# A change to a kernel

A Trainium2 kernel in raw Bass. Each change is traced through the code before it is run; then its result is given, and at the end why.

## The inputs

From the reference program:

~~~python
kernel_name = 'mk_perceiver_d1_seqx_r4_063c63'
~~~

The reference program's inputs, by name, type and shape:

~~~text
x: float32 [4, 256, 256]
ctx_1024: float32 [4, 4096, 256]
mask_BxS2_bf0: bool [4, 4096]
L0_xattn_Wq: float32 [256, 256]
L0_xattn_bq: float32 [256]
L0_xattn_Wkv: float32 [256, 512]
L0_xattn_bkv: float32 [512]
L0_xattn_Wout: float32 [256, 256]
L0_xattn_bout: float32 [256]
L0_attn_Wq: float32 [256, 256]
L0_attn_Wk: float32 [256, 256]
L0_attn_Wv: float32 [256, 256]
L0_attn_Wo: float32 [256, 256]
L0_attn_W_gamma: float32 [16]
L0_attn_b_gamma: float32 [16]
L0_attn_W_lambda: float32 [16]
L0_attn_b_lambda: float32 [16]
L0_ffn_gate_w: float32 [8, 256]
L0_ffn_wg: float32 [8, 128, 256]
L0_ffn_wu: float32 [8, 128, 256]
L0_ffn_wd: float32 [8, 256, 128]
L0_ffn_sg: float32 [128, 256]
L0_ffn_su: float32 [128, 256]
L0_ffn_sd: float32 [256, 128]
~~~

## The kernel

This version passes the check below. Parts that the changes do not touch are left out, as marked.

~~~python
from contextlib import ExitStack
import concourse.bass as bass
import concourse.mybir as mybir
from concourse.bass import ds
F32 = mybir.dt.float32
F32R = mybir.dt.float32r
BF16 = mybir.dt.bfloat16
U8 = mybir.dt.uint8
ALU = mybir.AluOpType
ACT = mybir.ActivationFunctionType
AX = mybir.AxisListType
P = 128
B, T, D = 4, 256, 256
S = 4096
H, HD = 16, 16
NC = D // P
NQ = T // P
NT = B * NQ
CH = 512
NCH = S // CH
KT = S // P
ROWS = 6 * HD
UNITS = 8
TASKS = 16
HPB = 4
LEAD = 22
SCALE = HD ** -0.5
LN_EPS = 1e-5
NORM_EPS2 = 1e-24
E, F = 8, 128
WEIGHTS_LOADED = 12 * 16
KEY_STATS = 10
K_PARTS = (0, 0, 0, 1, 1, 2)
Q_PARTS = (2, 1, 0, 1, 0, 0)
CTXT = 4
LAG = 3
HALF = S // 2
LAST = S - CH
FIRST = list(range(8)) + list(range(16, 22)) + list(range(8, 16))
EARLY_TASKS = {5: [(0, 1), (1, 2), (2, 3), (3, 4), (4, 5)], 6: [(5, 6), (6, 7), (7, 8), (8, 9), (9, 10)],
               7: [(10, 11), (11, 12), (12, 13), (13, 14)], 9: [(), (14, 17), (17, 20)], 10: [(), (), (20, 22)]}
SECOND, THIRD = 14, 20
ROW_LOADS = (1 + 6) * 16
FIRST_LOADS = ROW_LOADS + 6 * 16
LOADS = 12 * 16
SPLIT_PASSES = [(w, t, c) for c in range(NC) for w, t in ((0, 0), (0, 1), (1, 0))]
def build(nc, x, ctx_, mask, Wq, bq, Wkv, bkv, Wout, bout, Aq, Ak, Av, Ao, W_g, b_g, W_l, b_l,
          gate_w, wg, wu, wd, sg, su, sd, out):
    with ExitStack() as top:
        sems = {}
        def sem(name):
            if name not in sems:
                sems[name] = top.enter_context(nc.semaphore(name))
            return sems[name]
        def sb(name, shape, dt=F32, scope=top):
            return scope.enter_context(nc.sbuf_tensor(name, shape, dt))
        ps = top.enter_context(nc.psum_tensor("ps", [P, 8, 512], F32))
        rho_dram = nc.dram_tensor("rho_scratch", [B, H, T], F32)
        x_sb = sb("x_sb", [P, NT, D])
        on = sb("on", [P, NT, D])
        ident = sb("ident", [P, P])
        identb = sb("identb", [P, P], BF16)
        stats = sb("stats", [P, NT, 6])
        mv = sb("mv", [P, NT, 2])
        veps = sb("veps", [P, NT])
        rstd = sb("rstd", [P, NT])
        newt = sb("newt", [P, NT])
        mhalf = sb("mhalf", [P, NT])
        head_row = sb("head_row", [P, P // HD])
        gl_bc = sb("gl_bc", [P, 4, H])
        wout_sb = sb("wout_sb", [P, NC, D])
        loop = ExitStack()
        wq_sb = sb("wq_sb", [P, NC, D], scope=loop)
        wkv = [sb(f"wkv_{n}", [P, NC, 2 * D], F32R, scope=loop) for n in ("high", "low")]
        bq_col = sb("bq_col", [P, 2], scope=loop)
        bk_col = sb("bk_col", [P, 2], scope=loop)
        bv_bc = sb("bv_bc", [P, D], scope=loop)
        mrow = sb("mrow", [KT, B, P], BF16, scope=loop)
        qp = sb("qp", [P, 2, 3, B * T], BF16, scope=loop)
# ... lines 80 to 102 left out
        bout_bc = sb("bout_bc", [P, D], scope=setup)
        wkv_sb = sb("wkv_sb", [P, NC, 2 * D], scope=setup)
        setup.close()
        kp = sb("kp", [P, 2, 3, S], BF16, scope=loop)
# ... lines 107 to 152 left out
        K_LOADED = 3 * LOADS + LOADS // 2
        def early_range(c, place):
            at = EARLY_TASKS.get(c, [])
            return range(*at[place]) if place < len(at) and at[place] else range(0)
        def context_parts(c):
            return ctxT[c % CTXT], ctxT_low[c % CTXT]
        def value_bank(c, pair):
            return (0 if c == NCH - 1 else 4) + pair
        block = top.enter_context(nc.Block())
        NCK = 2 * NCH
        @block.sync
        def _(sp):
            sp.dma_start(x_sb[:, :, :], x.rearrange("b (q p) d -> p (b q) d", p=P)).then_inc(sem("x_loaded"), 16)
            loads = [
                (wq_sb[:, :, :], Wq.rearrange("(c p) n -> p c n", p=P)),
                (wkv_sb[:, :, :], Wkv.rearrange("(c p) n -> p c n", p=P)),
                (wout_sb[:, :, :], Wout.rearrange("(c p) n -> p c n", p=P)),
                (bq_col[:, :], bq.rearrange("(g p) -> p g", p=P)),
                (bk_col[:, :], bkv[0:D].rearrange("(g p) -> p g", p=P)),
                (bv_bc[:, :], bkv[D:2 * D].partition_broadcast(P)),
                (bout_bc[:, :], bout.partition_broadcast(P)),
                (mask_u8[:, :, :], mask.rearrange("b (c k) -> c b k", k=P)),
            ] + [(gl_bc[:, i, :], w.partition_broadcast(P)) for i, w in enumerate((W_g, b_g, W_l, b_l))]
            for dst, src in loads:
                sp.dma_start(dst, src, allow_slow_non_contiguous=dst.shape[-1] == 2).then_inc(sem("weights_loaded"), 16)
            assert len(loads) * 16 == WEIGHTS_LOADED
            ctx_v = ctx_.rearrange("b (c t p) d -> p (b c) t d", p=P, t=4)
            with sp.Fori(0, B) as b:
                def key_rows(h, lo, hi, done):
                    slot, g, p0 = h % 4, h // 8, HD * (h % 8)
                    for r, part in enumerate(K_PARTS):
                        sp.dma_start(kslot[slot][r * HD:(r + 1) * HD, lo:hi], kp[p0:p0 + HD, g, part, lo:hi]).then_inc(done, 16)
                def query_rows(h, done):
                    slot, g, p0 = h % 4, h // 8, HD * (h % 8)
                    for r, part in enumerate(Q_PARTS):
                        sp.dma_start(qslot[slot][r * HD:(r + 1) * HD, :], qp[p0:p0 + HD, g, part, ds(b * T, T)]).then_inc(done, 16)
                def load_values(h):
                    if h < 2:
                        sp.wait_ge(sem("v_evacuated"), b * NCK + NCK)
                    else:
                        sp.wait_ge(sem("pv_done"), b * (H * UNITS) + (h - 1) * UNITS + 2)
                    sp.dma_start(vslot[h % 2][:, :, :], vall[:, h, :, :]).then_inc(sem(f"v_loaded{h % 2}"), 16)
                for c in range(NCH):
                    sp.wait_ge(sem("ctx_transposed"), b * NCH + (c + 1))
                    sp.dma_start(ctx_raw[c % 2][:, :, :], ctx_v[:, ds(b * NCH + c, 1), :, :].rearrange(
                        "p o t d -> p (o t) d")).then_inc(sem(f"ctx_loaded{c % 2}"), 16)
                    if 2 <= c < 6:
                        h = c - 2
                        sp.wait_ge(sem("mask_ready"), 1)
                        sp.dma_start(kslot[h][96:97, :].rearrange("o (c k) -> o c k", k=P),
                                     mrow[:, ds(b, 1), :].rearrange("c o k -> c (o k)")).then_inc(sem(f"k_first{h}"), 16)
                        query_rows(h, sem(f"k_first{h}"))
                    if c == 6:
                        sp.wait_ge(sem("k_low"), b * NCK + NCK // 2)
                        key_rows(0, 0, HALF, sem("k_first0"))
                key_rows(1, 0, HALF, sem("k_first1"))
                sp.wait_ge(sem("k_low"), b * NCK + (NCK - 2))
                key_rows(0, HALF, LAST, sem("k_second"))
                sp.wait_ge(sem("k_low"), b * NCK + NCK)
                key_rows(0, LAST, S, sem("k_loaded0"))
                key_rows(1, HALF, S, sem("k_loaded1"))
                load_values(0)
                load_values(1)
                for h in range(2, 4):
                    key_rows(h, 0, S, sem(f"k_loaded{h}"))
                for t in range(1, H - 1):
                    if t + 3 < H:
                        h = t + 3
                        sp.wait_ge(sem("s2_done"), b * (H * UNITS) + (h - 3) * UNITS)
                        key_rows(h, 0, S, sem(f"k_loaded{h % 4}"))
                        query_rows(h, sem(f"k_loaded{h % 4}"))
                    load_values(t + 1)
            sp.wait_ge(sem("loop_done"), 1)
            for i, w in enumerate((Aq, Ak, Av, Ao)):
                sp.dma_start(araw[:, i, :, :], w.rearrange("(c p) n -> p c n", p=P)).then_inc(sem("a_loaded"), 16)
            sp.wait_ge(sem("rhoT_ready"), 1)
            for b in range(B):
                sp.dma_start(rho_dram[b].rearrange("h (q t) -> q h t", q=NQ),
                             rhoT[b * NQ * H:(b + 1) * NQ * H, :]).then_inc(sem("rho_stored"), 16)
            sp.wait_ge(sem("rho_stored"), B * 16)
            for b in range(B):
                if b >= 2:
                    sp.wait_ge(sem("scan_done"), 4 * (b - 1))
                for hg in range(4):
                    src = rho_dram[b, 4 * hg:4 * hg + 4, :]
                    dst = rows[b % 2][:, 4 * hg:4 * hg + 4, :]
                    sp.dma_start(dst[:, :, 0:T], src.partition_broadcast(P)).then_inc(sem(f"rows_loaded{hg}_{b % 2}"), 16)
                    sp.dma_start(dst[:, :, T:T + P], src[:, P:T].partition_broadcast(P)).then_inc(sem(f"rows_loaded{hg}_{b % 2}"), 16)
            sp.wait_ge(sem("x2_ready"), 4)
            sp.dma_start(g_raw[:, :], gate_w).then_inc(sem("gate_loaded"), 16)
            def load_expert(i, buf, g3, u3, d3):
                sp.wait_ge(sem("w_transposed"), i + 1)
                done = sem(f"w_loaded{buf}")
                sp.dma_start(wraw[buf][:, 0, :], g3).then_inc(done, 16)
                sp.dma_start(wraw[buf][:, 1, :], u3).then_inc(done, 16)
                sp.dma_start(wraw[buf][:, 2, :].rearrange("p (c f) -> p c f", c=NC),
                             d3.rearrange("(c p) f -> p c f", p=P)).then_inc(done, 16)
            with sp.Fori(0, E // 2) as e2:
                for k in range(2):
                    e = e2 * 2 + k
                    load_expert(e, k, wg[ds(e, 1), :, :].rearrange("o f d -> (o f) d"),
                                wu[ds(e, 1), :, :].rearrange("o f d -> (o f) d"),
                                wd[ds(e, 1), :, :].rearrange("o d f -> (o d) f"))
            load_expert(E, 0, sg, su, sd)
            out_v = out.rearrange("b (q p) d -> p (b q) d", p=P)
            for q in range(4):
                sp.wait_ge(sem("down_read"), E * NT + 2 + (2 * q + 2))
                sp.dma_start(out_v[:, 2 * q:2 * q + 2, :], x_sb[:, 2 * q:2 * q + 2, :]).then_inc(sem("out_stored"), 16)
            sp.wait_ge(sem("out_stored"), 64)
        @block.gpsimd
        def _(pool):
            pool.sem_inc(sem("mt_parts"), 8)
            pool.memset(ident[:, :], 0.0).then_inc(sem("pool_const"), 1)
            pool.memset(identb[:, :], 0.0).then_inc(sem("pool_const"), 1)
            pool.memset(mhalf[:, :], -0.5).then_inc(sem("pool_const"), 1)
            pool.memset(mt[:, :, :, :], 1.0).then_inc(sem("pool_const"), 1)
            pool.wait_ge(sem("pool_const"), 4)
            for m in (ident, identb):
                pool.affine_select(out=m[:, :], in_=m[:, :], compare_op=ALU.not_equal, fill=1.0, base=0, pattern=[[-1, P]],
                                   channel_multiplier=1).then_inc(sem("ident_ready"), 1)
            pool.wait_ge(sem("ident_ready"), 2)
            pool.memset(head_row[:, :], 1.0).then_inc(sem("head_row"), 1)
            for n, (sign, base) in enumerate(((1, 0), (-1, HD - 1))):
                pool.wait_ge(sem("head_row"), n + 1)
                pool.affine_select(out=head_row[:, :], in_=head_row[:, :], compare_op=ALU.is_ge, fill=0.0, base=base,
                                   pattern=[[-sign * HD, P // HD]], channel_multiplier=sign).then_inc(sem("head_row"), 1)
            pool.wait_ge(sem("head_row"), 3)
            for s in range(4):
                pool.memset(kslot[s][96:100, :], 1.0).then_inc(sem("slot_ones"), 1)
                pool.wait_ge(sem("slot_ones"), 2 * s + 1)
                pool.memset(qslot[s][96:100, :], 1.0).then_inc(sem("slot_ones"), 1)
                pool.wait_ge(sem("slot_ones"), 2 * s + 2)
            pool.memset(vall[:, :, :, HD], 1.0).then_inc(sem("slot_ones"), 1)
            def inverse_root(name):
                pool.wait_ge(sem(name + "_var"), 1)
                pool.tensor_tensor(rstd[:, :], veps[:, :], mhalf[:, :], ALU.pow).then_inc(sem(name + "_root"), 1)
            inverse_root("ln1")
            with pool.Fori(0, B) as b:
                def split_max(Hn, par):
                    pool.wait_ge(sem("nm_ready"), Hn + 3)
                    pool.wait_ge(sem("mt_transposed"), Hn + 1)
                    pool.sem_inc(sem("pool_past"), 1)
                    part = sem("mt_parts")
                    pool.tensor_copy(mt[:, par, :, 1], nm[:, par, :]).then_inc(part, 1)
                    pool.wait_ge(part, Hn * 4 + 9)
                    pool.tensor_tensor(nmr[:, :], nm[:, par, :], mt[:, par, :, 1], ALU.subtract).then_inc(part, 1)
                    pool.wait_ge(part, Hn * 4 + 10)
                    pool.sem_inc(sem("pool_past"), 1)
                    pool.tensor_copy(mt[:, par, :, 2], nmr[:, :]).then_inc(part, 1)
                    pool.wait_ge(part, Hn * 4 + 11)
                    pool.tensor_tensor(mt[:, par, :, 3], nmr[:, :], mt[:, par, :, 2], ALU.subtract).then_inc(part, 1)
                with pool.Fori(0, H // 2) as g:
                    for k in range(2):
                        split_max(b * H + (g * 2 + k), k)
            pool.wait_ge(sem("loop_done"), 1)
            pool.memset(starts[:, :, :], 0.0).then_inc(sem("starts0"), 1)
            pool.wait_ge(sem("starts0"), 1)
            for part, w in ((starts[:, :, 0:T], T), (starts[:, :, T:T + P], P)):
                pool.affine_select(out=part, in_=part, compare_op=ALU.not_equal, fill=1.0, base=0,
                                   pattern=[[0, HPB], [-1, w]], channel_multiplier=1).then_inc(sem("starts_ready"), 1)
            inverse_root("ln2")
            inverse_root("ln3")
            pool.wait_ge(sem("x2_ready"), 4)
            pool.memset(lower[:, :, :], 1.0).then_inc(sem("lower0"), 1)
            pool.wait_ge(sem("lower0"), 1)
            pool.affine_select(out=lower[:, :, :], in_=lower[:, :, :], compare_op=ALU.is_gt, fill=0.0, base=0,
                               pattern=[[1, E], [-1, E]], channel_multiplier=0).then_inc(sem("lower_ready"), 1)
        @block.tensor
        def _(pe):
            def transpose(dst, src, idt, **k):
                return pe.matmul(dst, src, idt, start=True, stop=True, is_transpose=True, **k)
            def transpose_all(name, src):
                if name == "on":
                    pe.wait_ge(sem("on_ready"), B)
                for c in range(NC):
                    for half in range(2):
                        for i in range(4):
                            t = half * 4 + i
                            if name != "on":
                                pe.wait_ge(sem(name + "_normed"), t + 1)
                            m = transpose(ps[:, 2 * c + half, i * P:(i + 1) * P], src[:, t, c * P:(c + 1) * P], ident[:, :])
                        m.then_inc(sem(name + "_turned"), 1)
            pe.sem_inc(sem("ctx_transposed"), 2)
            pe.sem_inc(sem("affinity"), 4)
            pe.sem_inc(sem("mixed"), 4)
            pe.sem_inc(sem("pv_done"), 2)
            pe.sem_inc(sem("accT_done"), 1)
            pe.sem_inc(sem("mt_transposed"), 2)
            pe.sem_inc(sem("w_transposed"), 2)
            pe.sem_inc(sem("down_done"), NT)
            pe.wait_ge(sem("ident_ready"), 2)
            transpose_all("ln1", sxn)
            pe.wait_ge(sem("ln1T_ready"), 4)
            pe.wait_ge(sem("weights_loaded"), WEIGHTS_LOADED)
            for g in range(2):
                for half in range(2):
                    i = 2 * g + half
                    for c in range(NC):
                        m = pe.matmul(ps[:, 4 + i, :], wq_sb[:, c, g * P:(g + 1) * P],
                                      sxnT[:, c, half * 512:(half + 1) * 512], start=c == 0, stop=c == NC - 1)
                    m.then_inc(sem("q_proj"), 1)
            pe.wait_ge(sem("q_low"), 4)
            pe.wait_ge(sem("acc_zero"), 1)
            pe.wait_ge(sem("wkv_low"), 1)
            with pe.Fori(0, B) as b:
                def turn(c):
                    pe.wait_ge(sem(f"ctx_loaded{c % 2}"), b * (8 * NCH) + 16 * (c // 2 + 1))
                    if c:
                        pe.wait_ge(sem("ctxT_lows"), b * NCH + c)
                    for dc in range(NC):
                        for t in range(4):
                            m = transpose(ps[:, dc, t * P:(t + 1) * P], ctx_raw[c % 2][:, t, dc * P:(dc + 1) * P], ident[:, :])
                    m.then_inc(sem("ctx_transposed"), 1)
                def project_keys(c):
                    pe.wait_ge(sem("ctxT_lows"), b * NCH + (c + 1))
                    for g in range(2):
                        if c:
                            pe.wait_ge(sem("k_rest"), b * NCK + (2 * c - 1 + g))
                        for n, (wi, ti, dc) in enumerate(SPLIT_PASSES):
                            m = pe.matmul(ps[:, 2 + g, :], wkv[wi][:, dc, g * P:(g + 1) * P], context_parts(c)[ti][:, dc, :],
                                          start=n == 0, stop=n == len(SPLIT_PASSES) - 1)
                        m.then_inc(sem("k_proj"), 1)
                        early_tasks(c, 3 + g)
                def project_values(c):
                    if c == NCH - 1:
                        pe.wait_ge(sem("ctxT_lows"), b * NCH + NCH)
                    for pair in range(2):
                        if c:
                            pe.wait_ge(sem("v_evacuated"), b * NCK + (2 * c - 1 + pair))
                        for j in range(2):
                            t = 2 * pair + j
                            for n, (wi, ti, dc) in enumerate(SPLIT_PASSES):
                                m = pe.matmul(ps[:, value_bank(c, pair), j * D:(j + 1) * D],
                                              context_parts(c)[ti][:, dc, t * P:(t + 1) * P], wkv[wi][:, dc, D:2 * D],
                                              start=n == 0, stop=n == len(SPLIT_PASSES) - 1)
                        m.then_inc(sem("v_proj"), 1)
                        early_tasks(c + LAG, 1 + pair)
                def max_product(H0, n, i, bank):
                    kc, qt = divmod(i % TASKS, NQ)
                    slot = (i // TASKS) % 4
                    pe.wait_ge(sem("max_read"), H0 * TASKS + (n + 1))
                    pe.matmul(ps[:, bank, :], qslot[slot][0:ROWS + 1, qt * P:(qt + 1) * P],
                              kslot[slot][0:ROWS + 1, kc * 512:(kc + 1) * 512], start=True, stop=True
                              ).then_inc(sem("s1_done"), 1)
                def first_tasks(lo, hi):
                    for n in range(lo, hi):
                        if n == 0:
                            pe.wait_ge(sem("slot_ones"), 9)
                            pe.wait_ge(sem("o_reduced"), b * H + 2)
                        if n in (0, 8):
                            pe.wait_ge(sem(f"k_first{n // 8}"), b * FIRST_LOADS + FIRST_LOADS)
                        if n == SECOND:
                            pe.wait_ge(sem("k_second"), b * (6 * 16) + 6 * 16)
                        if n == THIRD:
                            pe.wait_ge(sem("k_loaded0"), b * K_LOADED + LOADS // 2)
                        max_product(b * H, n, FIRST[n], 6 + n % 2)
                def early_tasks(c, place):
                    for n in early_range(c, place):
                        first_tasks(n, n + 1)
                turn(0)
                for c in range(NCH + LAG):
                    if c + 1 < NCH:
                        turn(c + 1)
                    early_tasks(c, 0)
                    if c >= LAG:
                        project_values(c - LAG)
                    if c < NCH:
                        project_keys(c)
                def max_task(H0, i, g0):
                    hh, k = divmod(i, TASKS)
                    slot, turns = hh % 4, hh // 4
                    if k == 0 or i == LEAD:
                        if slot >= 2:
                            pe.wait_ge(sem(f"k_first{slot}"), b * ROW_LOADS + ROW_LOADS)
                        pe.wait_ge(sem(f"k_loaded{slot}"), b * K_LOADED + (g0 * LOADS + LOADS * turns + LOADS // 2))
                    max_product(H0, i, i, 4 + i % 2)
                def turn_max(H0, hh):
                    pe.wait_ge(sem("mt_parts"), H0 * 4 + (4 * hh + 12))
                    pe.wait_ge(sem("o_reduced"), H0 + (hh + 1))
                    bank = ps[96:100, 6 + hh % 2, 0:P].bitcast(BF16)
                    for qt in range(NQ):
                        m = transpose(bank[:, qt * P:(qt + 1) * P], mt[:, hh % 2, qt, :], identb[:, :], tile_position=(0, 96))
                    m.then_inc(sem("mt_transposed"), 1)
                def steps(H0, g0, lo, hi, first=False, last=False):
                    for s in range(lo, hi):
                        hh, u = divmod(s, UNITS)
                        slot = hh % 4
# ... lines 440 to 463 left out
                def weigh(H0, g0, s):
                    hh, u = divmod(s, UNITS)
                    pe.wait_ge(sem("exp_done"), H0 * UNITS + (s + 3))
                    if u == 0:
                        pe.wait_ge(sem("o_reduced"), H0 + (hh + 1))
                        pe.wait_ge(sem(f"v_loaded{hh % 2}"), b * (H * 8) + g0 * (HPB * 8) + 16 * (hh // 2 + 1))
                    for j in range(4):
                        m = pe.matmul(ps[32 * j:32 * j + HD + 1, 6 + hh % 2, 0:T], vslot[hh % 2][:, 4 * u + j, :],
                                      pT[s % 2][:, j, :], start=u == 0, stop=u == UNITS - 1, tile_position=(0, 32 * j))
                    m.then_inc(sem("pv_done"), 1)
# ... lines 474 to 481 left out
            def token_products(name, left, right, chunks):
                for t in range(NT):
                    for c in range(chunks):
                        m = pe.matmul(ps[:, 4 + t // 2, (t % 2) * D:(t % 2 + 1) * D], left[:, c, t * P:(t + 1) * P], right[:, c, :],
                                      start=c == 0, stop=c == chunks - 1)
                    if t % 2:
                        m.then_inc(sem(name), 1)
# ... lines 489 to 503 left out
            def project_queries(b, g):
                if not (g == 0 and isinstance(b, int) and b == 0):
                    pe.wait_ge(sem("rec_q_ready"), b * 2 + g)
                for i, w in enumerate((aqT, avT)):
                    for c in range(NC):
                        m = pe.matmul(ps[:, 0, i * T:(i + 1) * T], w[:, c, g * P:(g + 1) * P], xn2T[:, c, ds(b * T, T)],
                                      start=c == 0, stop=c == NC - 1)
                m.then_inc(sem("qv_proj"), 1)
# ... lines 512 to 525 left out
            def affinity_of(b, hg):
                o = 1 + 3 * (hg % 2)
                pe.wait_ge(sem("rec_q_ready"), b * 2 + (hg // 2 + 1))
                pe.wait_ge(sem("weighted"), b * 8 + (2 * hg + 6))
                for a in range(2):
                    pe.matmul(ps[:, o + a, :], vT[hg // 2][:, 0:P], qd[hg][:, 2 * a:2 * a + 2, :], start=True, stop=True)
                pe.matmul(ps[:, o + 2, :], vT[hg // 2][:, P:T], qd[hg][:, :, P:T], start=True, stop=True
                          ).then_inc(sem("affinity"), 1)
# ... lines 534 to 582 left out
            def turn_weights(e, k, nth):
                pe.wait_ge(sem(f"w_loaded{k}"), nth)
                pe.wait_ge(sem("wT_ready"), e * 2 + 2)
                for i in range(2):
                    for c in range(NC):
                        transpose(ps[:, 0, (2 * i + c) * P:(2 * i + c + 1) * P], wraw[k][:, i, c * P:(c + 1) * P], ident[:, :])
                for c in range(NC):
                    m = transpose(ps[:, 1, c * P:(c + 1) * P], wraw[k][:, 2, c * P:(c + 1) * P], ident[:, :])
                m.then_inc(sem("w_transposed"), 1)
            def gate_up(e, k):
                pe.wait_ge(sem("wT_ready"), e * 2 + 4)
                for half in range(2):
                    pe.wait_ge(sem("h_ready"), e * 2 + (half + 1))
                    for i in range(2):
                        for c in range(NC):
                            m = pe.matmul(ps[:, 2 + 2 * half + i, :], wT[k][:, i, c * P:(c + 1) * P],
                                          xn3T[:, c, half * 512:(half + 1) * 512], start=c == 0, stop=c == NC - 1)
                    m.then_inc(sem("gu_done"), 1)
            def down(e, k):
                for t in range(NT):
                    pe.wait_ge(sem("h_ready"), e * 2 + (t // 4 + 3))
                    pe.wait_ge(sem("down_read"), e * NT + (t + 1))
                    pe.matmul(ps[:, 6 + t % 2, 0:D], hT[k][:, t * P:(t + 1) * P], wT[k][:, 2, :],
                              start=True, stop=True).then_inc(sem("down_done"), 1)
            turn_weights(0, 0, 48)
            with pe.Fori(0, E // 2) as e2:
                for k in range(2):
                    e = e2 * 2 + k
                    gate_up(e, k)
                    turn_weights(e + 1, 1 - k, e2 * 48 + 48 * (k + 1))
                    if k == 0:
                        pe.wait_ge(sem("logits_read"), 1)
                    down(e, k)
            gate_up(E, 0)
            down(E, 0)
        @block.scalar
        def _(act):
            def copy(dst, src):
                return act.activation(dst, src, ACT.Copy)
            act.sem_inc(sem("exp_done"), 2)
            act.wait_ge(sem("weights_loaded"), WEIGHTS_LOADED)
            copy(wkv[0][:, :, :], wkv_sb[:, :, :]).then_inc(sem("wkv_high"), 1)
            act.sem_inc(sem("wT_ready"), 2)
            for i in range(4):
                act.wait_ge(sem("ln1_turned"), i + 1)
                copy(sxnT[:, i // 2, (i % 2) * 512:(i % 2 + 1) * 512], ps[:, i, :]).then_inc(sem("ln1T_ready"), 1)
            for i in range(4):
                g, half = divmod(i, 2)
                cols = slice(half * 512, (half + 1) * 512)
                act.wait_ge(sem("q_proj"), i + 1)
                act.activation(qp[:, g, 0, cols], ps[:, 4 + i, :], ACT.Identity, bias=bq_col[:, g:g + 1]).then_inc(sem("q_high"), 1)
                act.wait_ge(sem("q_rest"), i + 1)
                copy(qp[:, g, 1, cols], r1[i % 2][:, :]).then_inc(sem("q_mid"), 1)
            with act.Fori(0, B) as b:
                def evacuate(c):
                    act.wait_ge(sem("ctx_transposed"), b * NCH + (c + 3))
                    if c >= CTXT:
                        act.wait_ge(sem("v_proj"), b * NCK + 2 * (c - CTXT + 1))
                    copy(ctxT[c % CTXT][:, :, :], ps[:, 0:2, :]).then_inc(sem("ctxT_ready"), 1)
                def values(c, pair):
                    act.wait_ge(sem("v_proj"), b * NCK + (2 * c + pair + 1))
                    kt = 4 * c + 2 * pair
                    copy(vall[:, :, kt:kt + 2, 0:HD].rearrange("p h k e -> p k h e"),
                         ps[:, value_bank(c, pair), :].rearrange("p (k h e) -> p k h e", k=2, h=H)).then_inc(sem("v_evacuated"), 1)
                act.wait_ge(sem("slot_ones"), 9)
                evacuate(0)
                for c in range(NCH):
                    cols = slice(c * CH, (c + 1) * CH)
                    if c + 1 < NCH:
                        evacuate(c + 1)
                    if c >= LAG:
                        values(c - LAG, 0)
                        values(c - LAG, 1)
                    for g in range(2):
                        act.wait_ge(sem("k_proj"), b * NCK + (2 * c + g + 1))
                        act.activation(kp[:, g, 0, cols], ps[:, 2 + g, :], ACT.Identity, bias=bk_col[:, g:g + 1]).then_inc(sem("k_high"), 1)
                    for g in range(2):
                        act.wait_ge(sem("k_rest"), b * NCK + (2 * c + g + 1))
                        copy(kp[:, g, 1, cols], r1[g][:, :]).then_inc(sem("k_mid"), 1)
                for c in range(NCH - LAG, NCH):
                    values(c, 0)
                    values(c, 1)
                def qrow(H0, hh):
                    act.wait_ge(sem("mt_transposed"), H0 + (hh + 3))
                    copy(qslot[hh % 4][96:100, :], ps[96:100, 6 + hh % 2, 0:P].bitcast(BF16)).then_inc(sem("qrow_ready"), 1)
                def steps(H0, lo, hi, first=False, last=False):
                    for s in range(lo, hi):
                        hh, u = divmod(s, UNITS)
                        live = not (last and s >= HPB * UNITS)
                        if live:
                            act.wait_ge(sem("s2_done"), H0 * UNITS + (s + 1))
                            act.wait_ge(sem("pv_done"), H0 * UNITS + (s + 1))
                            act.activation(pT[s % 2][:, :, :], ps[:, 2 * (s % 2):2 * (s % 2) + 2, :].rearrange(
                                "p a (j t) -> p (a j) t", j=2), ACT.Exp, scale=SCALE).then_inc(sem("exp_done"), 1)
                        if u == 0 and not (first and hh == 0):
                            act.wait_ge(sem("pv_done"), H0 * UNITS + (s + 2))
                            act.wait_ge(sem("accT_done"), H0 + hh)
                            copy(accS[:, :], ps[:, 6 + (hh - 1) % 2, 0:T]).then_inc(sem("acc_copied"), 1)
                        if u == 6 and live and not (last and hh == HPB - 1):
                            qrow(H0, hh + 1)
                Hb = b * H
                qrow(Hb, 0)
                steps(Hb, 0, 4, first=True)
# ... lines 686 to 688 left out
            def turned(name, dst):
                for i in range(4):
                    act.wait_ge(sem(name + "_turned"), i + 1)
                    copy(dst[:, i // 2, (i % 2) * 512:(i % 2 + 1) * 512], ps[:, i, :]).then_inc(sem(name + "T_ready"), 1)
# ... lines 693 to 697 left out
            for i in range(4):
                act.wait_ge(sem("rk_proj"), i + 1)
                copy(k_sb[:, 2 * i:2 * i + 2, :], ps[:, 4 + i, :].rearrange("p (q e) -> p q e", q=2)).then_inc(sem("rk_ready"), 1)
            def place(b, g):
                act.wait_ge(sem("qv_proj"), b * 2 + (g + 1))
                act.wait_ge(sem("affinity"), b * 4 + (2 * g + 2))
                for hg in (2 * g, 2 * g + 1):
                    for h in range(HPB):
                        r = HPB * (hg % 2) + h
                        act.activation(qd[hg][:, h, :], ps[:, 0, 0:T], ACT.Copy, scale=head_row[:, r:r + 1]).then_inc(sem("q_placed"), 1)
                copy(vT[g][:, :], ps[:, 0, T:2 * T]).then_inc(sem("rec_q_ready"), 1)
            def key_batch(b, kb):
                act.wait_ge(sem("mixed"), b * 4 + 1)
                copy(kkb[kb][:, :, :], kk[:, ds(b * NQ, NQ), :]).then_inc(sem("kkb_ready"), 1)
            def mixed(b, hg):
                act.wait_ge(sem("mixed"), b * 4 + (hg + 5))
                copy(yT[:, hg, ds(b * T, T)], ps[:, 7, 0:T]).then_inc(sem("y_ready"), 1)
            def batch(b, kb, more=True):
                mixed(b, 0)
                if more:
                    place(b + 1, 0)
                mixed(b, 1)
                mixed(b, 2)
                if more:
                    place(b + 1, 1)
                    key_batch(b + 1, 1 - kb)
                mixed(b, 3)
            act.wait_ge(sem("head_row"), 3)
            place(0, 0)
            act.wait_ge(sem("kn_var"), 1)
            act.activation(sm["t"][:, :], sm["ss"][:, :], ACT.Sqrt).then_inc(sem("kn_sqrt"), 1)
# ... lines 729 to 732 left out
            copy(rhoT[:, :], ps[:, 3, 0:P]).then_inc(sem("rhoT_ready"), 1)
            place(0, 1)
            act.wait_ge(sem("ao_turned"), 1)
            copy(aoT[:, :, :], ps[:, 1:3, :].rearrange("p b (c e) -> p (b c) e", c=2)).then_inc(sem("aoT_ready"), 1)
# ... lines 737 to 747 left out
            def weights(e, k):
                act.wait_ge(sem("w_transposed"), e + 3)
                act.wait_ge(sem("down_done"), e * NT)
                copy(wT[k][:, 0:2, :], ps[:, 0, :].rearrange("p (i f) -> p i f", i=2)).then_inc(sem("wT_ready"), 1)
                copy(wT[k][:, 2, :], ps[:, 1, 0:D]).then_inc(sem("wT_ready"), 1)
            def gates(e):
                for half in range(2):
                    act.wait_ge(sem("gu_done"), e * 2 + (half + 1))
                    act.wait_ge(sem("h_ready"), e * 2 + (half + 1))
                    act.activation(silu[half][:, :], ps[:, 2 + 2 * half, :], ACT.Silu).then_inc(sem("silu_done"), 1)
# ... lines 758 to 764 left out
                    gates(e2 * 2 + k)
                    weights(e2 * 2 + (k + 1), 1 - k)
            gates(E)
        @block.vector
        def _(dve):
            def normalise(name, n, src, dst, base, lane):
                for t in range(n):
                    dve.bn_stats(stats[:, t, :], src[:, t, :]).then_inc(sem(name + "_stats"), 1)
                dve.wait_ge(sem(name + "_stats"), base * n + n)
                dve.sem_inc(sem("dve_past"), 1)
                for t in range(n):
                    dve.bn_aggr(mv[:, t, :], stats[:, t, :]).then_inc(sem(name + "_aggr"), 1)
                dve.wait_ge(sem(name + "_aggr"), base * n + n)
                dve.tensor_scalar(veps[:, 0:n], mv[:, 0:n, 1], LN_EPS, None, ALU.add).then_inc(sem(name + "_var"), 1)
                refine(name, rstd[:, 0:n], veps[:, 0:n], newt[:, 0:n], base)
                for t in range(n):
                    dve.tensor_scalar(dst[:, t, :], src[:, t, :], mv[:, t, 0:1], rstd[:, t:t + 1], ALU.subtract,
                                      ALU.mult).then_inc(sem(name + "_normed"), 1)
            def refine(name, y, v, tmp, base):
                step = sem(name + "_newton")
                dve.wait_ge(sem(name + "_root"), base + 1)
                dve.tensor_tensor(tmp, y, y, ALU.mult).then_inc(step, 1)
                dve.wait_ge(step, base * 4 + 1)
                dve.tensor_tensor(tmp, tmp, v, ALU.mult).then_inc(step, 1)
                dve.wait_ge(step, base * 4 + 2)
                dve.tensor_scalar(tmp, tmp, -0.5, 1.5, ALU.mult, ALU.add).then_inc(step, 1)
                dve.wait_ge(step, base * 4 + 3)
                dve.tensor_tensor(y, y, tmp, ALU.mult).then_inc(step, 1)
                dve.wait_ge(step, base * 4 + 4)
            dve.sem_inc(sem("max_read"), 2)
            dve.sem_inc(sem("nm_ready"), 2)
            dve.sem_inc(sem("o_reduced"), 2)
            dve.sem_inc(sem("h_ready"), 2)
            dve.sem_inc(sem("down_read"), 2)
            dve.sem_inc(sem("weighted"), 8)
            dve.wait_ge(sem("x_loaded"), 16)
            normalise("ln1", NT, x_sb, sxn, 0, 0)
            dve.wait_ge(sem("weights_loaded"), WEIGHTS_LOADED)
            dve.wait_ge(sem("ln1_normed"), NT)
            dve.tensor_tensor(x_sb[:, :, :], x_sb[:, :, :], bout_bc[:, :].unsqueeze(1).broadcast_to([P, NT, D]),
                              ALU.add).then_inc(sem("xb_ready"), 1)
            dve.tensor_scalar(mrow[:, :, :], mask_u8[:, :, :], -3e38, 10.0, ALU.mult, ALU.mult).then_inc(sem("mask_ready"), 1)
            for i in range(4):
                g, half = divmod(i, 2)
                cols = slice(half * 512, (half + 1) * 512)
                dve.wait_ge(sem("q_high"), i + 1)
                dve.scalar_tensor_tensor(out=r1[i % 2][:, :], in0=ps[:, 4 + i, :], scalar=bq_col[:, g:g + 1],
                                         in1=qp[:, g, 0, cols], op0=ALU.add, op1=ALU.subtract).then_inc(sem("q_rest"), 1)
                dve.wait_ge(sem("q_mid"), i + 1)
                dve.wait_ge(sem("q_rest"), i + 1)
                dve.tensor_tensor(qp[:, g, 2, cols], r1[i % 2][:, :], qp[:, g, 1, cols], ALU.subtract).then_inc(sem("q_low"), 1)
            dve.wait_ge(sem("wkv_high"), 1)
            dve.tensor_tensor(wkv[1][:, :, :], wkv_sb[:, :, :], wkv[0][:, :, :], ALU.subtract).then_inc(sem("wkv_low"), 1)
            dve.wait_ge(sem("q_rest"), 4)
            dve.wait_ge(sem("q_low"), 4)
            dve.memset(ps[:, 6:8, :], 0.0).then_inc(sem("acc_zero"), 1)
            with dve.Fori(0, B) as b:
                def max_read(H0, n, i, bank):
                    hh, k = divmod(i, TASKS)
                    kc, qt = divmod(k, NQ)
                    par = hh % 2
                    if k == 0:
                        dve.wait_ge(sem("nm_ready"), H0 + (hh + 1))
                    dve.wait_ge(sem("s1_done"), H0 * TASKS + (n + 1))
                    dve.tensor_reduce(pm[:, par, qt, kc:kc + 1], ps[:, bank, :], AX.X, ALU.max).then_inc(sem("max_read"), 1)
                    if k == TASKS - 1:
                        dve.wait_ge(sem("max_read"), H0 * TASKS + (n + 3))
                        dve.wait_ge(sem("mt_parts"), H0 * 4 + (hh * 4 + 4))
                        dve.tensor_reduce(nm[:, par, :], pm[:, par, :, :], AX.X, ALU.max, negate=True).then_inc(sem("nm_ready"), 1)
                def first_tasks(lo, hi):
                    for n in range(lo, hi):
                        max_read(b * H, n, FIRST[n], 6 + n % 2)
                def early_tasks(c, place):
                    for n in early_range(c, place):
                        first_tasks(n, n + 1)
                def context_low(c):
                    high, low = context_parts(c)
                    dve.wait_ge(sem("ctxT_ready"), b * NCH + (c + 1))
                    dve.tensor_tensor(low[:, :, :], ps[:, 0:2, :], high[:, :, :], ALU.subtract).then_inc(sem("ctxT_lows"), 1)
                context_low(0)
                for c in range(NCH):
                    cols = slice(c * CH, (c + 1) * CH)
                    if c + 1 < NCH:
                        context_low(c + 1)
                    for place in range(3):
                        early_tasks(c, place)
                    for g in range(2):
                        dve.wait_ge(sem("k_high"), b * NCK + (2 * c + g + 1))
                        if c:
                            dve.wait_ge(sem("k_low"), b * NCK + (2 * c - 1 + g))
                        dve.scalar_tensor_tensor(out=r1[g][:, :], in0=ps[:, 2 + g, :], scalar=bk_col[:, g:g + 1],
                                                 in1=kp[:, g, 0, cols], op0=ALU.add, op1=ALU.subtract).then_inc(sem("k_rest"), 1)
                        if g == 0:
                            early_tasks(c, 3)
                    for g in range(2):
                        dve.wait_ge(sem("k_mid"), b * NCK + (2 * c + g + 1))
                        dve.wait_ge(sem("k_rest"), b * NCK + (2 * c + g + 1))
                        dve.tensor_tensor(kp[:, g, 2, cols], r1[g][:, :], kp[:, g, 1, cols], ALU.subtract).then_inc(sem("k_low"), 1)
                        if g == 0:
                            early_tasks(c, 4)
                for c in range(NCH, NCH + LAG):
                    for place in range(3):
                        early_tasks(c, place)
                def steps(H0, g0, lo, hi, first=False, last=False):
                    for s in range(lo, hi):
                        hh, u = divmod(s, UNITS)
                        for i in (LEAD + 2 * s, LEAD + 2 * s + 1):
                            if not (last and i >= HPB * TASKS):
                                max_read(H0, i, i, 4 + i % 2)
                        if u == 3 and not (first and hh == 0):
                            dve.wait_ge(sem("accT_done"), H0 + (hh + 1))
                            dst = o_un[:, ds(g0 * (NQ * (HD + 1)) + (hh - 1) * NQ * (HD + 1), NQ * (HD + 1))]
                            dve.tensor_reduce(dst.rearrange("p (q c) -> p q c", q=NQ),
                                              ps[:, 6 + (hh - 1) % 2, T:2 * T].rearrange("p (q j c) -> p q c j", q=NQ, j=4)[:, :, 0:HD + 1, :],
                                              AX.X, ALU.add).then_inc(sem("o_reduced"), 1)
                Hb = b * H
                steps(Hb, 0, 0, 4, first=True)
                with dve.Fori(0, H // HPB - 1) as g:
                    steps(Hb + g * HPB, g * HPB, 4, 36)
                steps(Hb + (H - HPB), H - HPB, 4, 36, last=True)
                dve.wait_ge(sem("o_reduced"), b * H + (H + 2))
                dve.reciprocal(rden[:, :, :], o_un4[:, :, :, HD]).then_inc(sem("rden_ready"), 1)
                dve.wait_ge(sem("rden_ready"), b + 1)
                dve.tensor_tensor(on[:, ds(b * NQ, NQ), :].rearrange("p q (h e) -> p q h e", h=H), o_un4[:, :, :, 0:HD],
# ... lines 889 to 909 left out
            def chain(name, ins):
                n[0] += 1
                ins.then_inc(sem(name), 1)
                dve.wait_ge(sem(name), n[0])
# ... lines 914 to 942 left out
            def scan(b, kb, turns, hg):
                dve.wait_ge(sem(f"rows_loaded{hg}_{kb}"), turns * 32 + 32)
                dve.wait_ge(sem("mixed"), b * 4 + (hg + 1))
                row = rows[kb][:, 4 * hg:4 * hg + 4, :]
                dve.memset(row[:, :, 0:T + 1:T], 0.0).then_inc(sem("rows_cut"), 1)
                dve.wait_ge(sem("rows_cut"), b * 4 + (hg + 1))
                dve.tensor_tensor_scan(flat(dec[hg][:, :, :]), flat(row), flat(starts[:, :, :]), 0.0,
                                       ALU.mult, ALU.add).then_inc(sem("scan_done"), 1)
            def weight(b, hg):
                o = 1 + 3 * (hg % 2)
                dve.wait_ge(sem("affinity"), b * 4 + (hg + 5))
                dve.wait_ge(sem("scan_done"), b * 4 + (hg + 1))
                w1, w2 = dec[hg][:, :, 0:T], dec[hg][:, :, T:T + P]
                dve.tensor_tensor(w1, w1, ps[:, o:o + 2, :].rearrange("p a (h t) -> p (a h) t", h=2), ALU.mult).then_inc(sem("weighted"), 1)
                dve.tensor_tensor(w2, w2, ps[:, o + 2, :].rearrange("p (h t) -> p h t", h=4), ALU.mult).then_inc(sem("weighted"), 1)
            def batch(b, kb, turns, more=True):
                for hg in range(4):
                    weight(b, hg)
                    if hg == 0:
                        scan(b, kb, turns, 3)
                    elif more:
                        scan(b + 1, 1 - kb, turns + kb, hg - 1)
# ... lines 965 to 982 left out
            chain("route", dve.tensor_reduce(mx8[:, :], lg[:, :, :], AX.X, ALU.max))
            dve.tensor_tensor(lg[:, :, :], lg[:, :, :], over_e(mx8), ALU.subtract).then_inc(sem("lg_shifted"), 1)
            dve.wait_ge(sem("lg_exp"), 1)
            chain("route", dve.tensor_reduce(sum8[:, :], pr[:, :, :], AX.X, ALU.add))
# ... lines 987 to 1023 left out
_INS = ['x', 'ctx_1024', 'mask_BxS2_bf0', 'L0_xattn_Wq', 'L0_xattn_bq', 'L0_xattn_Wkv', 'L0_xattn_bkv', 'L0_xattn_Wout',
# ... lines 1025 to 1027 left out
def kernel(**inputs):
# ... lines 1029 to 1033 left out
    for name in _INS:
        a = np.ascontiguousarray(inputs[name])
        arrays[f"in_{name}_dram"] = a
        args.append(nc.dram_tensor(f"in_{name}_dram", a.shape, mybir.dt.from_np(a.dtype), kind="ExternalInput").ap())
    o = nc.dram_tensor("out_0_dram", (B, T, D), F32, kind="ExternalOutput").ap()
# ... lines 1039 to 1042 left out
~~~

## The check

Each version is built for the chip and then run in the instruction-level simulator with its race detector on. The run must end, and the outputs must be finite and agree with the reference within bounds. A version can fail by a data race, a semaphore race, a deadlock, NaN or inf, wrong values, a read of memory that it has not written, or a refusal by the build. The simulator fills memory that was never written with NaN and refuses most reads of bytes that still belong to an earlier tile. The race detector takes semaphore waits and drains, with what follows from them, as order. Queue order serves between TensorE's matmuls and transposes, except in the row-tile case below; on another engine it does not order a compute instruction's write after an earlier compute instruction's read, whatever the distance. It also counts as data races, when nothing orders them, two engines on one PSUM bank and 32-partition quadrant, reads included; two matmuls from different row tiles of one tiling mode into one bank and quadrant; and two Pool instructions in which different Q7 cores both read or both write the same 16 partitions, the cores being counted from each operand's start partition. A wait on an engine's compute instruction covers its earlier compute instructions. Most reads of SBUF or PSUM bytes last written under another tensor's name are refused, padding included.

## Change 1, to the kernel above

~~~diff
--- before.py
+++ after.py
@@ -37,8 +37,8 @@
 HALF = S // 2
 LAST = S - CH
 FIRST = list(range(8)) + list(range(16, 22)) + list(range(8, 16))
-EARLY_TASKS = {5: [(0, 1), (1, 2), (2, 3), (3, 4), (4, 5)], 6: [(5, 6), (6, 7), (7, 8), (8, 9), (9, 10)],
-               7: [(10, 11), (11, 12), (12, 13), (13, 14)], 9: [(), (14, 17), (17, 20)], 10: [(), (), (20, 22)]}
+EARLY_TASKS = {5: [(), (), (0, 1), (1, 2), (2, 3)], 6: [(3, 4), (4, 5), (5, 6), (6, 7), (7, 8)],
+               7: [(8, 9), (9, 10), (10, 11), (11, 12), (12, 13)], 8: [(), (), (13, 14)], 9: [(), (14, 17), (17, 20)], 10: [(), (), (20, 22)]}
 SECOND, THIRD = 14, 20
 ROW_LOADS = (1 + 6) * 16
 FIRST_LOADS = ROW_LOADS + 6 * 16
@@ -199,6 +199,7 @@
                     if 2 <= c < 6:
                         h = c - 2
                         sp.wait_ge(sem("mask_ready"), 1)
+                        sp.wait_ge(sem("q_low"), 4)
                         sp.dma_start(kslot[h][96:97, :].rearrange("o (c k) -> o c k", k=P),
                                      mrow[:, ds(b, 1), :].rearrange("c o k -> c (o k)")).then_inc(sem(f"k_first{h}"), 16)
                         query_rows(h, sem(f"k_first{h}"))
@@ -271,6 +272,10 @@
                 pool.affine_select(out=m[:, :], in_=m[:, :], compare_op=ALU.not_equal, fill=1.0, base=0, pattern=[[-1, P]],
                                    channel_multiplier=1).then_inc(sem("ident_ready"), 1)
             pool.wait_ge(sem("ident_ready"), 2)
+            def inverse_root(name):
+                pool.wait_ge(sem(name + "_var"), 1)
+                pool.tensor_tensor(rstd[:, :], veps[:, :], mhalf[:, :], ALU.pow).then_inc(sem(name + "_root"), 1)
+            inverse_root("ln1")
             pool.memset(head_row[:, :], 1.0).then_inc(sem("head_row"), 1)
             for n, (sign, base) in enumerate(((1, 0), (-1, HD - 1))):
                 pool.wait_ge(sem("head_row"), n + 1)
@@ -283,10 +288,6 @@
                 pool.memset(qslot[s][96:100, :], 1.0).then_inc(sem("slot_ones"), 1)
                 pool.wait_ge(sem("slot_ones"), 2 * s + 2)
             pool.memset(vall[:, :, :, HD], 1.0).then_inc(sem("slot_ones"), 1)
-            def inverse_root(name):
-                pool.wait_ge(sem(name + "_var"), 1)
-                pool.tensor_tensor(rstd[:, :], veps[:, :], mhalf[:, :], ALU.pow).then_inc(sem(name + "_root"), 1)
-            inverse_root("ln1")
             with pool.Fori(0, B) as b:
                 def split_max(Hn, par):
                     pool.wait_ge(sem("nm_ready"), Hn + 3)
@@ -351,8 +352,6 @@
                         m = pe.matmul(ps[:, 4 + i, :], wq_sb[:, c, g * P:(g + 1) * P],
                                       sxnT[:, c, half * 512:(half + 1) * 512], start=c == 0, stop=c == NC - 1)
                     m.then_inc(sem("q_proj"), 1)
-            pe.wait_ge(sem("q_low"), 4)
-            pe.wait_ge(sem("acc_zero"), 1)
             pe.wait_ge(sem("wkv_low"), 1)
             with pe.Fori(0, B) as b:
                 def turn(c):
@@ -398,6 +397,7 @@
                     for n in range(lo, hi):
                         if n == 0:
                             pe.wait_ge(sem("slot_ones"), 9)
+                            pe.wait_ge(sem("acc_zero"), 1)
                             pe.wait_ge(sem("o_reduced"), b * H + 2)
                         if n in (0, 8):
                             pe.wait_ge(sem(f"k_first{n // 8}"), b * FIRST_LOADS + FIRST_LOADS)
@@ -800,6 +800,8 @@
             dve.wait_ge(sem("x_loaded"), 16)
             normalise("ln1", NT, x_sb, sxn, 0, 0)
             dve.wait_ge(sem("weights_loaded"), WEIGHTS_LOADED)
+            dve.wait_ge(sem("wkv_high"), 1)
+            dve.tensor_tensor(wkv[1][:, :, :], wkv_sb[:, :, :], wkv[0][:, :, :], ALU.subtract).then_inc(sem("wkv_low"), 1)
             dve.wait_ge(sem("ln1_normed"), NT)
             dve.tensor_tensor(x_sb[:, :, :], x_sb[:, :, :], bout_bc[:, :].unsqueeze(1).broadcast_to([P, NT, D]),
                               ALU.add).then_inc(sem("xb_ready"), 1)
@@ -813,8 +815,6 @@
                 dve.wait_ge(sem("q_mid"), i + 1)
                 dve.wait_ge(sem("q_rest"), i + 1)
                 dve.tensor_tensor(qp[:, g, 2, cols], r1[i % 2][:, :], qp[:, g, 1, cols], ALU.subtract).then_inc(sem("q_low"), 1)
-            dve.wait_ge(sem("wkv_high"), 1)
-            dve.tensor_tensor(wkv[1][:, :, :], wkv_sb[:, :, :], wkv[0][:, :, :], ALU.subtract).then_inc(sem("wkv_low"), 1)
             dve.wait_ge(sem("q_rest"), 4)
             dve.wait_ge(sem("q_low"), 4)
             dve.memset(ps[:, 6:8, :], 0.0).then_inc(sem("acc_zero"), 1)
@@ -844,10 +844,11 @@
                 context_low(0)
                 for c in range(NCH):
                     cols = slice(c * CH, (c + 1) * CH)
+                    early_tasks(c, 0)
                     if c + 1 < NCH:
                         context_low(c + 1)
-                    for place in range(3):
-                        early_tasks(c, place)
+                    early_tasks(c, 1)
+                    early_tasks(c, 2)
                     for g in range(2):
                         dve.wait_ge(sem("k_high"), b * NCK + (2 * c + g + 1))
                         if c:
~~~

### Trace

1. The hunks in order.
 - `EARLY_TASKS`: tasks 0 to 13 move later; chunk 8 gains place 2. Touches banks 6 and 7, `s1_done`, `max_read`.
 - SP: new `wait_ge(q_low, 4)` before the mask row and query rows, for 2 <= c < 6.
 - Pool: `inverse_root("ln1")` moves from after the `vall` memset to before the `head_row` memset. Touches `rstd`, `veps`, `mhalf`, `ln1_root`.
 - PE: the waits on `q_low` and `acc_zero` leave the place before the loop; `acc_zero` returns at n == 0.
 - DVE: the `wkv[1]` subtraction moves before `xb_ready`.
 - DVE: `early_tasks(c, 0)` moves before `context_low(c + 1)`.

2. Task table. Are all tasks issued once and in order? Chunk 5 gives 0,1,2 at places 2,3,4; chunk 6 gives 3 to 7; chunk 7 gives 8 to 12; chunk 8 place 2 gives 13; chunk 9 gives 14 to 19; chunk 10 gives 20, 21. PE runs place 2 of chunk 8 in `project_values(5)`, pair 1. DVE runs it in `for c in range(NCH, NCH + LAG)`. The total is 22 = LEAD, and both sides agree.

3. Do the task moves deadlock?
 - Task 0 needs `k_first0` = 208 at b = 0. SP issues those key rows at c = 6, after `ctx_transposed` >= 7 (turn(4)) and `k_low` >= 8 (chunk 3). PE at chunk 5 has already passed turn(6) and `project_keys(4)`, and DVE finishes chunk 3 with no task in it. SP issues the load of chunk 6 itself before its `k_low` wait.
 - Middle trip, chunk 6: PE turn(7) needs `ctxT_lows` >= 7, which is `context_low(6)`, in DVE's trip 5. PE then issues task 3, needing `max_read` >= 4: initial 2 plus tasks 0 and 1. DVE reads task 3 first, then waits `ctxT_ready` >= 8. ACT's `evacuate(7)` needs `v_proj` >= 8, from PE's `project_values(3)`. Between its pairs stands task 4, needing `max_read` >= 5, given by tasks 0 to 2. No cycle.
 - Task 8 needs `k_first1`, whose key rows go out after SP's chunk loop; its last `ctx_transposed` wait is 8, turn(5). PE is at chunk 7. No cycle there either.

4. PE's removed waits. Which orders went with `q_low` >= 4?
 - Banks 0 to 3: turn(0) and `project_keys(0)` overwrite what ACT read for `sxnT`; `pe.wait_ge(sem("ln1T_ready"), 4)` remains.
 - Banks 4 and 5: `project_values(0)` comes at PE chunk 3, after waits on `ctxT_lows` >= 1. DVE increments that after all its reads for `q_rest`, which themselves follow ACT's `q_high`. Ordered.
 - Banks 6 and 7: task 0 waits on `acc_zero`, and DVE's memset follows the q work.
 - `qp` read by SP's `query_rows`: the new wait covers it. `q_low` 4 follows `q_mid` and `q_high` for all four i.

5. `kp` takes freed setup space. Could ACT write it while `wkv_sb` is still read? The first `k_high` needs `k_proj` >= 1, behind `ctxT_lows` >= 1, which comes after DVE's last setup work. PE's own reads of `sxnT` precede `k_proj`. Closed for the printed names; some setup names are left out.

6. DVE's moved subtraction. `wkv_high` comes from ACT's first activation after `weights_loaded`, with no dependence on the later DVE work. DVE waits for both. PE still waits `wkv_low` >= 1. `r1` is reused by `k_rest` only after DVE's own waits on `q_rest` and `q_low`. Fine.

7. Pool's moved `inverse_root`. Operands: `mhalf` is covered by `pool_const` >= 4, and `veps` by `ln1_var`. `ln1_var` needs only `x_loaded` and DVE's statistics, so Pool is not stuck. Q7 cores: `kslot[s][96:100]` starts at partition 96, whereas full tensors give those partitions to another core; `pool.wait_ge(sem("head_row"), 3)` comes after both the pow and `head_row`, covering them. That part closes.

8. What did the old position of `inverse_root` order? In the old code `ln1_root` came after every slot memset, so a wait on it covered `pool.memset(kslot[s][96:100, :], 1.0)`. DVE waited `ln1_root`, PE waited `q_low`, and SP's wait at c = 2 on `ctx_transposed` followed. Now `ln1_root` precedes those memsets. Who else orders them before SP's DMA into `kslot[h][96:97, :]`? Both write row 96 of the slot.

9. SP at b = 0, c = 2, h = 0, wait by wait.
 - `ctx_transposed` >= 3: initial 2 plus turn(0). turn(0) needs `ctx_loaded0` >= 16 and has no `ctxT_lows` wait (`if c:`). Before it PE waits on `ident_ready`, `ln1_normed`, `ln1T_ready`, `weights_loaded`, `wkv_low`. PE's `slot_ones` wait sits at n == 0, chunk 5.
 - `mask_ready` >= 1: DVE, after `ln1_root`, `wkv_high`, `ln1_normed`. None is a later Pool instruction.
 - `q_low` >= 4: DVE with ACT's `q_high` and `q_mid`. ACT's `act.wait_ge(sem("slot_ones"), 9)` comes inside its Fori, after those.
 - SP itself never waits on `slot_ones`, and its earlier DMA loads are not dependent on it.
 So no chain reaches the memset of `kslot[0]` from the DMA.

10. Are h = 1 to 3 affected? At c = 3 SP needs `ctx_transposed` >= 4, turn(1), which needs `ctxT_lows` >= 1, hence `ctxT_ready` >= 1, hence ACT's `evacuate(0)` after `slot_ones` >= 9. Those are ordered. Only slot 0's row 96 is exposed. `query_rows` writes rows 0 to 95 of `qslot[0]`, apart from 96:100, so it adds no overlap.

11. Could timing hide it? The memset may well finish first in time, yet between a Pool compute instruction and a DMA that SP issues the detector takes only waits and drains, with what follows from them, as order. The two writes, Pool's memset and the SP-issued DMA, overlap in `kslot[0]` row 96 with no semaphore between them.

12. Weighing. The task table, the DVE reorder, the PE waits and `wkv_low` all hold. The order lost by moving `inverse_root("ln1")` ahead of the slot memsets is missing on every schedule, at b = 0, c = 2. A wrong mask row would only follow if the memset landed late. The forecast is a data race on `kslot[0][96]`.

Verdict before the run: it fails with a data race (chance of passing: 4 in 100).

### Result

The version failed with a data race.

~~~text
RaceCondition: Single-core race (core 0)
WRITE(kslot0) without proper synchronization with prior op WRITE(kslot0) which is Pool instruction #16, but this WRITE is only synchronized with Pool instructions through #12. The current op is SDMA packets on HWDGE queue of SP (qSPDynamicHW) engines 0,1,2,3,4,5,6,7,8,9,10,11,12,13,14,15 (#16 on engine 0).
Prior Instruction I-873 :  PL Memset wait:S[head_row]>=3 out=[dt.bfloat16@kslot0_set+393216:[[4096, 4], [1, 4096]]] mode=Const constant=16256  update:S[slot_ones]++1
Current Instruction I-104 :  SP DMACopy out=[dt.bfloat16@kslot0_set+393216:[[4096, 1], [128, 32], [1, 128]]] in=[dt.bfloat16@mrow_set:R[SP_tmp_102][[512, 32], [1, 1], [1, 128]]] queue=qSPDynamicHW mode=Copy oob_is_err=True cce_op=AluOpType.bypass single_packet=False ant_dge_precooked=False  update:S[k_first0]+=16
~~~

## Trying a fix

Step 9 found it. Pool #16 is the `kslot0` memset on four partitions, which raises `slot_ones`; SP's mask-row DMA at c = 2, raising `k_first0`, is ordered only behind Pool #12. A wait on `slot_ones` in SP before that DMA restores the order and keeps the early `inverse_root`.

~~~diff
--- before.py
+++ after.py
@@ -201,4 +201,5 @@
                         sp.wait_ge(sem("mask_ready"), 1)
                         sp.wait_ge(sem("q_low"), 4)
+                        sp.wait_ge(sem("slot_ones"), 9)
                         sp.dma_start(kslot[h][96:97, :].rearrange("o (c k) -> o c k", k=P),
                                      mrow[:, ds(b, 1), :].rearrange("c o k -> c (o k)")).then_inc(sem(f"k_first{h}"), 16)
~~~

Pool raises `slot_ones` nine times, four pairs plus the `vall` memset, each chained by a wait, so 9 covers every slot memset, and later trips pass at once. Pool reaches them with only `ln1_var` to wait for, which depends on `x_loaded` and DVE, so no deadlock arises. `head_row` and `vall` keep their readers' waits. The remaining risk is a second race hidden by the first, from the waits that PE lost or in left-out lines; that seems small. Chance of passing: 88 in 100.

The patched version passed the check.

The run confirms that `sp.wait_ge(sem("slot_ones"), 9)` cures the race in the simulator and that no second fault was hidden; the patched version was not run on a chip. The wait is wider than slot 0 needs: its `kslot` memset gives the first increment, so the overlap of the first row loads with the later memsets is given up. By the waits traced in step 9, a wait in PE before turn(0) would also order the two writes; that version was not run. All parts of the change stay.

## Why change 1 failed

The rule is the check's: only semaphore waits and drains, with what follows from them, order Pool's memset and the DMA that SP issues. Before the change `inverse_root("ln1")` followed every slot memset, so DVE's wait on `ln1_root` carried them into `mask_ready`, which SP waits on.

A chip lacks the order too: the Trainium skill's architecture overview calls unsynchronised access by independent engines a real hazard. A late memset would replace the mask row with 1.0. Whether the timing ever lets that happen was not tried on a chip.

The trace in hindsight. The forecast was right, and by the real cause. Steps 8 and 9 decided it: they ask what the old place of `inverse_root` ordered and go through SP's waits at c = 2.

Recounted: `k_first0` reaches 16 + 96 + 96 = 208; task 3 needs `max_read` >= 4; `evacuate(7)` needs `v_proj` >= 8. Step 10's limit to slot 0 agrees with `kslot0` in the message.

Step 5 rests partly on left-out setup names. The pass of the patched version settles, for the simulator, the doubts about deadlock, the PE waits and `kp`.

To carry over. When an instruction that signals a semaphore moves ahead of others on its engine, list the reads and writes its signal used to cover, and check that each later access that conflicts with one of them, a DMA's included, is still ordered after it by waits, drains or what follows from them (between TensorE's matmuls and transposes queue order serves, except in the row-tile case), on the first trip as well as on later ones.
